# A change to a kernel

A Trainium2 kernel in raw Bass. Each change is traced through the code before it is run; then its result is given, and at the end why.

## The inputs

From the reference program:

~~~python
kernel_name = 'mk_perceiver_d1_seqx_r4_f0b60f'
~~~

The reference program's inputs, by name, type and shape:

~~~text
x: float32 [64, 32, 256]
ctx_768: float32 [64, 257, 192]
L0_xattn_Wq: float32 [256, 256]
L0_xattn_bq: float32 [256]
L0_xattn_Wk: float32 [192, 256]
L0_xattn_bk: float32 [256]
L0_xattn_Wv: float32 [192, 256]
L0_xattn_bv: float32 [256]
L0_xattn_Wo: float32 [256, 256]
L0_xattn_bo: float32 [256]
L0_attn_Wr: float32 [256, 2]
L0_attn_br: float32 [2]
L0_attn_step_bias: float32 [3]
L0_attn_ln1_g: float32 [256]
L0_attn_ln1_b: float32 [256]
L0_attn_ln2_g: float32 [256]
L0_attn_ln2_b: float32 [256]
L0_attn_ls1: float32 [256]
L0_attn_ls2: float32 [256]
L0_attn_Wqkv: float32 [256, 768]
L0_attn_Wout: float32 [256, 256]
L0_attn_Wgate: float32 [256, 256]
L0_attn_Win_ssm: float32 [256, 512]
L0_attn_conv_w: float32 [256, 1, 4]
L0_attn_conv_b: float32 [256]
L0_attn_Wout_ssm: float32 [256, 256]
L0_attn_Wg: float32 [256, 8]
L0_attn_W1: float32 [8, 256, 512]
L0_attn_W2: float32 [8, 512, 256]
L0_attn_W3: float32 [8, 256, 512]
L0_ffn_Wr: float32 [256, 8]
L0_ffn_br: float32 [8]
L0_ffn_W1: float32 [8, 256, 1024]
L0_ffn_b1: float32 [8, 1024]
L0_ffn_W2: float32 [8, 1024, 256]
L0_ffn_b2: float32 [8, 256]
~~~

## The kernel

This version passes the check below. Parts that the changes do not touch are left out, as marked.

~~~python
from contextlib import ExitStack
import numpy as np
import concourse.bass as bass
from concourse import mybir
F32 = mybir.dt.float32
I32 = mybir.dt.int32
U32 = mybir.dt.uint32
F32R = mybir.dt.float32r
ALU = mybir.AluOpType
ACT = mybir.ActivationFunctionType
AXX = mybir.AxisListType.X
P = 128
B, L, D = 64, 32, 256
S, DC = 257, 192
H, HD = 16, 16
N = B * L
# ... lines 17 to 85 left out
def rest_of_context(pool, o, b, par, slot):
    pool.wait_ge(o["ch_ready"], b * 2 + 2)
    pool.tensor_tensor(o["cs"][:, par, 1, :, 0:S], o["ctx"][:, slot, :, par, :], o["cs"][:, par, 0, :, 0:S],
                       ALU.subtract).then_inc(o["cr_ready"], 1)
def query_phase(nc, io, xs, qs, finite, o, xw, csum, eps, load_early):
    with ExitStack() as st:
        p = Mem(nc, st)
        ident = p.sb("qa_ident", [P, P])
# ... lines 94 to 120 left out
        def _(sp):
            for c in range(4):
                sp.dma_start(xs[:, 4 * c:4 * c + 4, :],
                             io["x"].rearrange("(t p) d -> p t d", p=P)[:, 4 * c:4 * c + 4, :]).then_inc(x_loaded[c], 16)
                if c == 1:
                    sp.dma_start(ident[:], io["c_ident"]).then_inc(w_loaded, 16)
# ... lines 127 to 132 left out
        def _(pool):
# ... lines 134 to 142 left out
            for n, (a, ws) in enumerate(((xw["Wk"], o["wks"]), (xw["Wv"], o["wvs"]))):
                pool.wait_ge(o["wh_ready"], 3 * n + 2)
                pool.tensor_tensor(ws[:, 1, :], a[:, 0, :], ws[:, 0, :], ALU.subtract).then_inc(o["wl_ready"], 1)
                pool.wait_ge(o["wl_ready"], 2 * n + 1)
                pool.tensor_tensor(ws[64:P, 2, :], a[64:P, 1, :], ws[64:P, 2, :], ALU.subtract).then_inc(o["wl_ready"], 1)
# ... lines 148 to 154 left out
        def _(dve):
# ... lines 156 to 166 left out
            def scales(h):
                g = slice(HT * h, HT * h + HT)
                dve.wait_ge(sqrt_ready, h + 1)
                rsqrt_refined(dve, rt[:, g], rs[:, g], tmp[:, g], step, 5 * h, ve[:, g])
            def rest(c):
                for h in range(2):
                    dve.wait_ge(q_stored, 2 * c + h + 1)
                    part = [qs[:, a, h, 512 * c:512 * c + 512] for a in range(2)]
                    dve.scalar_tensor_tensor(out=part[1], in0=qp[:, c % 2, h, :], scalar=bq[:, h:h + 1], in1=part[0],
                                             op0=ALU.add, op1=ALU.subtract,
                                             accum_out=finite[:, 2 * B + 2 * c + h:2 * B + 2 * c + h + 1]
                                             ).then_inc(rest_stored, 1)
            def normalise(c):
                if c >= 2:
                    dve.wait_ge(tp_ready, 2 * c - 2)
                for j in range(4):
                    t = 4 * c + j
                    dve.tensor_scalar(xn[:, c % 2, j, :], xs[:, t, :], mv[:, t, 0:1], rs[:, t:t + 1],
                                      ALU.subtract, ALU.mult).then_inc(xn_ready, 1)
# ... lines 186 to 212 left out
        def _(act):
            def root(h):
                g = slice(T // 2 * h, T // 2 * h + T // 2)
# ... lines 216 to 220 left out
            for c in range(4):
                if c == 1:
                    act.wait_ge(xw.loaded, xw.total)
                    for a, ws in ((xw["Wk"], o["wks"]), (xw["Wv"], o["wvs"])):
                        for k in range(2):
                            act.activation(ws[:, 2 * k, :], a[:, k, :], ACT.Copy).then_inc(o["wh_ready"], 1)
                        act.activation(ws[0:64, 3, :], a[0:64, 1, :], ACT.Copy).then_inc(o["wh_ready"], 1)
                if c == 2:
                    act.wait_ge(o["pad_ready"], 1)
                    act.activation(o["cs"][:, :, :, :, S].rearrange("p a b c -> p (a b c)"), o["pad"][:], ACT.Copy
                                   ).then_inc(o["ch_pad_ready"], 1)
                    act.wait_ge(o["ctx_loaded"][0], 48)
                    for b in range(2):
                        for k in range(2):
                            act.activation(o["cs"][:, b, 0, k, 0:S], o["ctx"][:, 0, k, b, :], ACT.Copy,
# ... lines 236 to 241 left out
        def _(pe):
            pe.wait_ge(w_loaded, 48)
            def turn(c):
# ... lines 245 to 247 left out
                for k in range(2):
                    for j in range(4):
                        mm = pe.transpose(tp[:, c % 2, k, P * j:P * j + P], xn[:, c % 2, j, P * k:P * k + P], ident[:])
# ... lines 251 to 279 left out
def cross_attention_phase(nc, io, w, xs, qs, oT, finite, csum, mean, vlx, o, load_late, retired):
    with ExitStack() as st:
# ... lines 282 to 284 left out
        ident, istack, mask64, maskj = w["c_ident"], w["c_istack"], w["c_mask64"], w["c_maskj"]
# ... lines 286 to 346 left out
        def static(b):
            return isinstance(b, int)
# ... lines 349 to 368 left out
        def _(pe):
            pe.wait_ge(w.loaded, w.total)
            def project_k(b, par):
# ... lines 372 to 374 left out
                for h in range(2):
# ... lines 376 to 380 left out
                    out, c = kvp[:, (par + h) % 2, 0:SE], slice(P * h, P * h + P)
# ... lines 382 to 398 left out
            def scores(b, par):
                pe.wait_ge(q_ready, b * 2 + 2)
                for h in range(2):
# ... lines 402 to 405 left out
                    for n, (a, c) in enumerate(((0, 0), (0, 1), (1, 0))):
                        for j in range(2):
                            rows = slice(64 * j, 64 * j + 64)
# ... lines 409 to 411 left out
            def turn(b, par, h):
                pe.wait_ge(exp_ready, b * 4 + (2 * h + 2))
                pe.wait_ge(pT_ready, b * 2 + h)
                for g in (2 * h, 2 * h + 1):
                    for t in range(2):
                        c = (2 * (g % 2) + t) * P
                        mm = pe.transpose(ptp[:, c:c + P], pr[:, par, g, P * t:P * t + P], ident[:])
# ... lines 419 to 478 left out
        def _(pool):
# ... lines 480 to 484 left out
            def groups(a):
                return a.rearrange("p (g c) -> p g c", g=G)
# ... lines 487 to 490 left out
            def last_value(b, par, vs):
# ... lines 492 to 497 left out
                pool.tensor_tensor(groups(tl[:]), groups(vb[:, vs, :]), spread(plast[:, par, :]),
                                   ALU.mult).then_inc(tl_ready, 1)
            def normalise(b, par):
# ... lines 501 to 507 left out
                pool.tensor_tensor(groups(on[:]), groups(ol[:]), spread(rinv[:, par, :]), ALU.mult).then_inc(on_ready, 1)
# ... lines 509 to 531 left out
        def _(act):
# ... lines 533 to 539 left out
            def high_context(b, par, slot):
                if static(b):
                    act.wait_ge(ctx_loaded[slot], 48 * (b // 4 + 1))
                elif par == 0:
# ... lines 544 to 546 left out
                for k in range(2):
                    act.activation(cs[:, par, 0, k, 0:S], ctx[:, slot, k, par, :], ACT.Copy,
# ... lines 549 to 554 left out
            def store_v(b, par, vs):
# ... lines 556 to 558 left out
                act.activation(v[:, vs, :, :, :, 0:32].rearrange("p t g j c -> p (t g j) c"),
                               kvp[:, par, :].rearrange("p (n c) -> p n c", c=32), ACT.Copy).then_inc(v_ready, 1)
# ... lines 561 to 575 left out
        def _(dve):
            dve.wait_ge(w.loaded, w.total)
            def rest_k(b, par, h):
                dve.wait_ge(kh_ready, b * 2 + h + 1)
                dve.scalar_tensor_tensor(out=kT[:, par, 1, h, :], in0=kvp[:, (par + h) % 2, 0:SE], scalar=bk[:, h:h + 1],
                                         in1=kT[:, par, 0, h, :], op0=ALU.add, op1=ALU.subtract,
# ... lines 582 to 659 left out
def constants():
    p = np.arange(P)
    return {
# ... lines 663 to 668 left out
        "c_route": np.concatenate([
            (p[:, None] < p) - 1.0, np.ones((P, P)), np.tile(p % T != 0, (P, 1)), np.tile(np.arange(E), (P, 1)),
            np.tile(CAP * np.arange(E), (P, 1)), np.tile(CAP * np.arange(1, E + 1), (P, 1)),
# ... lines 672 to 700 left out
def merge_phase(nc, w, rc, oT, finite, mean, xs, xin, nT, idle, base, base_written, base_added, load_early):
    with ExitStack() as st:
        p = Mem(nc, st)
        wo, g1, b1, ident, ones = w["Wo"], w["g1"], w["b1"], rc["ident"], rc["ones"]
# ... lines 705 to 761 left out
        def _(pe):
# ... lines 763 to 773 left out
            def turn(i):
# ... lines 775 to 778 left out
                for k in range(2):
                    for j in range(GT):
                        mm = pe.transpose(tp[:, i % 2, k, P * j:P * j + P], xh[:, GT * i + j, P * k:P * k + P], ident[:])
# ... lines 782 to 789 left out
        def _(dve):
# ... lines 791 to 812 left out
            def scales(h):
                dve.wait_ge(step, link.n)
                g = slice(HT * h, HT * h + HT)
# ... lines 816 to 825 left out
            def normalise(dst, a, t, ready):
                dve.tensor_scalar(dst[:, t, :], xs[:, t, :], mv[:, t, 0:1], rs[:, a, t:t + 1],
                                  ALU.subtract, ALU.mult).then_inc(ready, 1)
# ... lines 829 to 849 left out
        def _(act):
            def root(h):
                g = slice(HT * h, HT * h + HT)
# ... lines 853 to 891 left out
def state_space_phase(nc, w, nT, xb_, sg, r_all, base_added, load_early):
    with ExitStack() as st:
# ... lines 894 to 984 left out
        def _(act):
            act.wait_ge(w.loaded, w.total)
            def step(s, par):
                act.wait_ge(x_ready, s + 1)
                act.wait_ge(conv, s * 8)
                act.activation(xp[:, :, :, 3:], xb[:].rearrange("p h (b q) -> p h b q", q=L), ACT.Copy).then_inc(x_stored, 1)
# ... lines 991 to 1038 left out
def add_share(pool, base, share, i):
    g = slice(GT * i, GT * i + GT)
    return pool.dma_start(base[0:N, :].rearrange("(p t) d -> p t d", p=P)[:, g, :], share[:, g, :], accum_op=ALU.add)
def self_attention_weights(io, m, rc, mw):
    w = Early(m, "aw_")
    w.add("c_mask4", [P, 4], (whole, io["c_mask4"]))
    w.tensors.update(c_ident=rc["ident"], ls1=mw["ls1"])
# ... lines 1046 to 1048 left out
def self_attention_phase(nc, w, rc, nT, sg, r_all, alpha, xb, stats, idle, ws, base, base_added, retired):
    with ExitStack() as st:
        p = Mem(nc, st, clear=True)
        p.sems += retired
        ident, mask4 = w["c_ident"], w["c_mask4"]
# ... lines 1054 to 1087 left out
        def placed(j, par):
            rows = slice(L * j, L * j + L)
# ... lines 1090 to 1092 left out
        def _(pe):
            pe.wait_ge(w.loaded, w.total)
            pe.wait_ge(woutl_ready, 1)
            def step(t, par):
# ... lines 1097 to 1106 left out
                if there(t, 1):
# ... lines 1108 to 1111 left out
                    for g in range(G):
                        mm = pe.transpose(pb[:, g, :], es[:, 4 * g:4 * g + 4, :].rearrange("p h k -> p (h k)"), ident[:])
                    mm.then_inc(pt_ready, 1)
                if there(t, 0):
                    for h in range(2):
                        for b in range(4):
                            for r in range(2):
                                rows = slice(64 * r, 64 * r + 64)
# ... lines 1120 to 1187 left out
        def _(act):
# ... lines 1189 to 1195 left out
            def share(c):
                act.wait_ge(xb_ready, c + 1)
                act.activation(sg[:, bass.ds(c, 1), :].rearrange("p t c -> p (t c)"),
                               xb[:, bass.ds(c, 1), :].rearrange("p t c -> p (t c)"), ACT.Copy,
                               scale=ws[:, bass.ds(c, 1)]).then_inc(sg_ready, 1)
            def copy_rows(c):
                if there(c, 1):
                    act.wait_ge(v_ready, c)
                act.activation(nS[:], nT[:, :, bass.ds(c * P, P)], ACT.Copy).then_inc(nS_ready, 1)
            def store_queries_and_keys(c, par):
# ... lines 1206 to 1208 left out
                act.activation(qkT[:, par], qkb[:], ACT.Copy).then_inc(qk_stored, 1)
            def step(t, par):
                if there(t, 0):
# ... lines 1212 to 1214 left out
                    for j in range(3):
                        dst, src = placed(j, par)
                        act.activation(dst, src, ACT.Copy).then_inc(va_placed, 1)
                if there(t, -1):
                    store_queries_and_keys(t + 1, 1 - par)
                if there(t, 1):
# ... lines 1221 to 1223 left out
                    act.activation(pT[:], pb[:], ACT.Copy).then_inc(pT_stored, 1)
# ... lines 1225 to 1236 left out
        def _(dve):
# ... lines 1238 to 1248 left out
            link(dve.tensor_tensor(rem[:, 1, :], rem[:, 0, :], w1[:], ALU.subtract))
# ... lines 1250 to 1253 left out
            def step(t, par):
                if there(t, 0):
# ... lines 1256 to 1261 left out
                    dve.tensor_tensor(es[:].rearrange("p (r h) k -> p r h k", r=2), scores,
                                      mx[:].rearrange("p (r h) -> p r h", r=2).unsqueeze(3).to_broadcast([P, 2, H // 2, L]),
                                      ALU.subtract).then_inc(es_ready, 1)
# ... lines 1265 to 1290 left out
E = 8
F1 = 512
F2 = 1024
CAP = 2 * N // E
# ... lines 1295 to 1301 left out
def routing_constants(io, m):
    w = Early(m, "rc_")
    w.add("route", [P, sum(n for _, n in ROUTE)], (whole, io["c_route"]))
    at = 0
    for name, n in ROUTE:
        w.tensors[name] = w["route"][:, at:at + n]
        at += n
    w.add("ident", [P, P], (whole, io["c_ident"]))
# ... lines 1310 to 1351 left out
def first_router_phase(nc, io, rc, eps, x, stats, rows, xh, lg, share, base, base_added, rs, shift, xd_ready, xa_ready, rows_written,
                       top, sel, sel_ready):
    with ExitStack() as st:
        p = Mem(nc, st)
        ident, gb, iota, ones, wg = rc["ident"], rc["gb"], rc["iota"], rc["ones"], rc["Wg"]
# ... lines 1357 to 1400 left out
        def _(act):
            act.wait_ge(var_ready, 1)
            act.activation(rt[:], mv[:, :, 1], ACT.Sqrt, bias=eps[:, 0:1]).then_inc(sqrt_ready, 1)
            def store_turned(i, k):
                act.wait_ge(tp_ready, 2 * i + k + 1)
                act.activation(xT[:, i, k, :], tp[:, i % 2, k, :], ACT.Copy).then_inc(xT_ready, 1)
            def store_logits(i):
                act.wait_ge(lp_ready, i + 1)
                act.activation(lgT[:, i, :], lp[:, i % 2, 0:P], ACT.Copy).then_inc(lgT_ready, 1)
# ... lines 1410 to 1423 left out
        def _(pe):
            def turn(i):
                if i >= 2:
                    pe.wait_ge(xT_ready, 2 * i - 2)
                for k in range(2):
                    for j in range(GT):
                        mm = pe.transpose(tp[:, i % 2, k, P * j:P * j + P], x[:, GT * i + j, P * k:P * k + P], ident[:])
# ... lines 1431 to 1440 left out
            def turn_logits(i):
                pe.wait_ge(lgT_ready, i + 1)
                pe.transpose(lq[:, i // 2, P * (i % 2):P * (i % 2) + P], lgT[:, i, :], ident[:]).then_inc(lq_ready, 1)
# ... lines 1444 to 1463 left out
        def _(dve):
# ... lines 1465 to 1470 left out
            dve.sem_inc(var_ready, 1)
# ... lines 1472 to 1480 left out
            for t in range(GT):
                dve.tensor_scalar(xh[:, t, :], x[:, t, :], mv[:, t, 0:1], rs[:, t:t + 1],
                                  ALU.subtract, ALU.mult).then_inc(xd_ready, 1)
# ... lines 1484 to 1489 left out
def route_phase(nc, pre, rc, top, sel, sel_ready, weight, te, source, target, place_of, lg, capped, load, opening, early_work, scalar_work, gather,
                weight_ready=None, first=None):
    J, M2 = J2 if capped else J1, 2 * T
    with ExitStack() as st:
# ... lines 1494 to 1500 left out
        nt, tb, tx = sb("nt", [P, E]), sb("tb", [P, E]), sb("tx", [P, E])
# ... lines 1502 to 1531 left out
        def _(act):
# ... lines 1533 to 1544 left out
            act.activation(values[:, :, 0, :], in_tile[:], ACT.Copy, scale=p1[:, 0:1]).then_inc(v0_ready, 1)
# ... lines 1546 to 1562 left out
        def _(dve):
# ... lines 1564 to 1567 left out
            if capped:
                dve.tensor_tensor(z[:], top[:, :, 1], top[:, :, 0], ALU.subtract).then_inc(exp_in, 1)
# ... lines 1570 to 1573 left out
            else:
                dve.tensor_tensor(lg[:], lg[:], top[:, :, 0:1].to_broadcast([P, T, E]), ALU.subtract).then_inc(exp_in, 1)
                dve.tensor_tensor(z[:], top[:, :, 1], top[:, :, 0], ALU.subtract).then_inc(exp_in, 1)
# ... lines 1577 to 1588 left out
            else:
# ... lines 1590 to 1592 left out
                link(dve.tensor_tensor_scan(out=tb[:], data0=ones[:, 0:E], data1=nt[:], initial=0.0,
                                            op0=ALU.mult, op1=ALU.add))
                link(dve.tensor_tensor(tx[:], tb[:], nt[:], ALU.subtract))
# ... lines 1596 to 1610 left out
            for c in range(4):
                part = slice(T // 2 * c, T // 2 * c + T // 2)
                dve.tensor_tensor(at_slot[:, part], lows[:].unsqueeze(1).to_broadcast([P, T // 2, P]),
                                  place[:, part].unsqueeze(2).to_broadcast([P, T // 2, P]), ALU.is_equal).then_inc(at_ready, 1)
            if not capped:
                link(dve.tensor_tensor(ge[:], tiles[0:1, 0:J1].unsqueeze(2).to_broadcast([1, J1, E]),
                                       tb[0:1, :].unsqueeze(1).to_broadcast([1, J1, E]), ALU.is_ge))
# ... lines 1618 to 1652 left out
def first_experts_buffers(m, w13, w2, places):
    at = {name: m.nc.alloc_sbuf_tensor_at("e1_" + name, [P, n * E, F1], F32R, offset=offset)
          for (name, n), offset in zip((("w1h", 2), ("w3h", 2), ("w13l", 4)), places)}
    return {"w13": w13, "w2": w2, **at, "x": m.sb("e1_x", [P, 2, D]),
            "x_loaded": [m.sem(f"e1_x_loaded{i}") for i in range(2)], "w1h_ready": m.sem("e1_w1h_ready"),
            "w3h_ready": m.sem("e1_w3h_ready"), "w3l_ready": m.sem("e1_w3l_ready")}
def high_w1_of(act, b, e):
    act.activation(b["w1h"][:, 2 * e:2 * e + 2, :], b["w13"][:, 4 * e:4 * e + 2, :], ACT.Copy).then_inc(b["w1h_ready"], 1)
def high_w3_of(act, b, e):
    act.activation(b["w3h"][:, 2 * e:2 * e + 2, :], b["w13"][:, 4 * e + 2:4 * e + 4, :], ACT.Copy).then_inc(b["w3h_ready"], 1)
def rest_w3_of(dve, b, e):
    dve.wait_ge(b["w3h_ready"], e + 1)
    dve.tensor_tensor(b["w13l"][:, 4 * e + 2:4 * e + 4, :], b["w13"][:, 4 * e + 2:4 * e + 4, :], b["w3h"][:, 2 * e:2 * e + 2, :],
                      ALU.subtract).then_inc(b["w3l_ready"], 1)
# ... lines 1667 to 1670 left out
def first_experts_phase(nc, rc, rows, base, shares, source, target, place_of, te, b, weight, lg, ws):
    with ExitStack() as st:
# ... lines 1673 to 1676 left out
        ident, gb, ls2 = rc["ident"], rc["gb"], rc["ls2"]
        xT = p.sb("e1_xT", [P, 2, P])
        xTs = p.sb("e1_xTs", [P, 2, 2, 2, P], F32R)
        s = p.sb("e1_s", [P, F1])
        h = p.sb("e1_h", [P, F1])
        hTs = p.sb("e1_hTs", [P, 2, 4, P], F32R)
        y = p.sb("e1_y", [P, 2, D])
        tb = p.ps("e1_tb", [P, 2, P])
        ab = p.ps("e1_ab", [P, F1])
        bb = p.ps("e1_bb", [P, F1])
        hb = p.ps("e1_hb", [P, 4, P])
# ... lines 1688 to 1697 left out
        t_ready = p.sem("e1_t_ready")
        xT_ready = p.sem("e1_xT_ready")
        xh_ready = p.sem("e1_xh_ready")
        xl_ready = p.sem("e1_xl_ready")
# ... lines 1702 to 1707 left out
        h_ready = p.sem("e1_h_ready")
        ht_ready = p.sem("e1_ht_ready")
        hh_ready = p.sem("e1_hh_ready")
        hl_ready = p.sem("e1_hl_ready")
# ... lines 1712 to 1717 left out
        def static(j):
            return isinstance(j, int)
# ... lines 1720 to 1727 left out
        def _(pool):
# ... lines 1729 to 1732 left out
            for j in range(J1 + 1):
                if j + 2 < J1:
                    pool.wait_ge(t_ready, j + 1)
# ... lines 1736 to 1750 left out
        def _(pe):
            def loads_of(j, par):
                return 16 * (j // 2 + 1) if static(j) else j * 8 + (16 if par == 0 else 8)
            def turn_x(j, par):
                pe.wait_ge(x_loaded[par], loads_of(j, par))
                pe.wait_ge(xT_ready, j * 2)
                for k in range(2):
                    mm = pe.transpose(tb[:, k, :], x[:, par, P * k:P * k + P], ident[:])
                mm.then_inc(t_ready, 1)
            def hidden(bank, par, high, low, at):
                for k in range(2):
                    for a, part in PARTS:
                        w = high[:, bass.ds(at[0] + k, 1), :] if part == 0 else low[:, bass.ds(at[1] + k, 1), :]
                        mm = pe.matmul(bank[:], xTs[:, par, a, k, :], w.rearrange("p a f -> p (a f)"),
                                       start=(k == 0 and (a, part) == (0, 0)), stop=(k == 1 and part == 1))
                return mm
            def step(j, par):
                if there(j, 0):
                    e = pe.value_load(te[0:1, bass.ds(j, 1)], min_val=0, max_val=E - 1)
                    pe.wait_ge(xl_ready, j + 1)
# ... lines 1771 to 1774 left out
                if there(j, 1):
                    pe.wait_ge(h_ready, j)
                    pe.wait_ge(hl_ready, j - 1)
                    for f in range(4):
                        mm = pe.transpose(hb[:, f, :], h[:, P * f:P * f + P], ident[:])
# ... lines 1780 to 1782 left out
                if there(j, 0):
                    pe.wait_ge(h_ready, j)
# ... lines 1785 to 1787 left out
                if there(j, 1):
                    pe.wait_ge(hh_ready, j)
                    pe.wait_ge(hl_ready, j)
                    pe.wait_ge(y_ready, j - 1)
                    pe.wait_ge(w2l_ready, j)
                    for f in range(4):
                        for a, part in PARTS:
                            mm = pe.matmul(yb[:], hTs[:, a, f, :], w2s[:, 1 - par, part, f, :],
# ... lines 1796 to 1800 left out
        def _(act):
            def turn_x(j, par):
                act.wait_ge(t_ready, j + 1)
                act.wait_ge(xl_ready, j)
                for k in range(2):
                    act.activation(xT[:, k, :], tb[:, k, :], ACT.Identity,
# ... lines 1807 to 1810 left out
                act.activation(xTs[:, par, 0], xT[:], ACT.Copy).then_inc(xh_ready, 1)
            def high_w2(j, par):
# ... lines 1813 to 1815 left out
                act.activation(w2s[:, par, 0], w2[:, bass.ds(e * 4, 4), :], ACT.Copy).then_inc(w2h_ready, 1)
            def step(j, par):
                if there(j, 1):
                    act.wait_ge(ht_ready, j)
                    act.wait_ge(yb_ready, j - 1)
                    act.activation(hTs[:, 0], hb[:], ACT.Copy).then_inc(hh_ready, 1)
                if there(j, -1):
                    turn_x(j + 1, 1 - par)
                if there(j, 0):
                    act.wait_ge(a_ready, j + 1)
                    act.wait_ge(h_ready, j)
# ... lines 1827 to 1840 left out
        def _(dve):
# ... lines 1842 to 1849 left out
            def rest_w1(e):
                dve.wait_ge(w1h_ready, e + 1)
                dve.tensor_tensor(w13l[:, 4 * e:4 * e + 2, :], w13[:, 4 * e:4 * e + 2, :], w1h[:, 2 * e:2 * e + 2, :],
                                  ALU.subtract).then_inc(w1l_ready, 1)
            def rest_w2(j, par):
                e = dve.value_load(te[0:1, bass.ds(j, 1)], min_val=0, max_val=E - 1)
                dve.wait_ge(w2h_ready, j + 1)
                dve.tensor_tensor(w2s[:, par, 1], w2[:, bass.ds(e * 4, 4), :], w2s[:, par, 0], ALU.subtract).then_inc(w2l_ready, 1)
            def rest_x(j, par):
                dve.wait_ge(xh_ready, j + 1)
                dve.tensor_tensor(xTs[:, par, 1], xT[:], xTs[:, par, 0], ALU.subtract).then_inc(xl_ready, 1)
            def step(j, par):
                if there(j, 1):
                    dve.wait_ge(hh_ready, j)
                    dve.tensor_tensor(hTs[:, 1], hb[:], hTs[:, 0], ALU.subtract).then_inc(hl_ready, 1)
                if there(j, -1):
                    rest_x(j + 1, 1 - par)
                if there(j, 0):
# ... lines 1868 to 1871 left out
                    dve.tensor_tensor(h[:], bb[:], s[:], ALU.mult).then_inc(h_ready, 1)
# ... lines 1873 to 1895 left out
def second_router_phase(nc, io, rc, eps, base, x2, xh, xb, rs, shift, xh_ready, top, sel, sel_ready):
    with ExitStack() as st:
        p = Mem(nc, st)
        ident, iota, ones, raw, br = rc["ident"], rc["iota"], rc["ones"], rc["F_Wr"], rc["F_br"]
# ... lines 1900 to 1937 left out
        def _(act):
# ... lines 1939 to 1942 left out
            def normalise(i):
                normalise_rows(act, xh, x2, shift, rs, range(GT * i, GT * i + GT), xh_ready)
            def store_turned(i):
                if i >= 2:
                    act.wait_ge(lp_ready, i - 1)
                for k in range(2):
                    act.wait_ge(tp_ready, 2 * i + k + 1)
                    act.activation(xT[:, i % 2, k, :], tp[:, i % 2, k, :], ACT.Copy).then_inc(xT_ready, 1)
            def store_logits(i):
                act.wait_ge(lp_ready, i + 1)
                act.activation(lgT[:, i, :], lp[:, i % 2, 0:P], ACT.Copy).then_inc(lgT_ready, 1)
# ... lines 1954 to 1969 left out
        def _(pe):
            def turn(i):
# ... lines 1972 to 1974 left out
                for k in range(2):
                    for j in range(GT):
                        mm = pe.transpose(tp[:, i % 2, k, P * j:P * j + P], x2[:, GT * i + j, P * k:P * k + P], ident[:])
# ... lines 1978 to 1987 left out
            def turn_logits(i):
                pe.wait_ge(lgT_ready, i + 1)
                pe.transpose(lq[:, i // 2, P * (i % 2):P * (i % 2) + P], lgT[:, i, :], ident[:]).then_inc(lq_ready, 1)
# ... lines 1991 to 2009 left out
        def _(dve):
# ... lines 2011 to 2017 left out
            def variances(h):
# ... lines 2019 to 2023 left out
                dve.sem_inc(var_ready, 1)
                link(dve.tensor_scalar(ve[:, HT * h:HT * h + HT], mv[:, HT * h:HT * h + HT, 1], EPS, None, ALU.add))
            def scales(h):
                g = slice(HT * h, HT * h + HT)
# ... lines 2028 to 2053 left out
def second_experts_buffers(m):
    b = {"w": (m.sb("e2_w1", [P, 2, 2, F2]), m.sb("e2_w2", [P, 2, F2 // P, D])),
         "w1s": m.sb("e2_w1s", [P, 2, 2, F2], F32R), "w2s": m.sb("e2_w2s", [P, 2, 2, F2 // P, D], F32R),
         "x": m.sb("e2_x", [P, 2, CAP // P, D + 2])}
    for name in ("w_loaded", "x_loaded"):
        b[name] = [m.sem(f"e2_{name}{i}") for i in range(2)]
    b["first_loaded"] = [m.sem(f"e2_first_loaded{i}") for i in range(CAP // P)]
    for name in ("w1h_ready", "w2h_ready"):
        b[name] = m.sem("e2_" + name)
    return b
def split_first_weights(act, b, eps, spare):
    act.wait_ge(b["w_loaded"][0], 32)
    for k in range(2):
        act.activation(b["w1s"][:, 0, k, :], b["w"][0][:, 0, k, :], ACT.Copy).then_inc(b["w1h_ready"], 1)
    for c in range(2):
        m = slice(F2 // P // 2 * c, F2 // P // 2 * c + F2 // P // 2)
        act.activation(b["w2s"][:, 0, 0, m, :], b["w"][1][:, 0, m, :], ACT.Copy).then_inc(b["w2h_ready"], 1)
    act.activation(spare[:, 0:1], eps[:], ACT.Gelu)
def second_experts_phase(nc, io, rc, rows, x2, source, target, first, b):
    ST = CAP // P
    M = F2 // P
    HB = 4
    w, w_loaded = b["w"], b["w_loaded"]
    w1, w2 = w
    w1s, w2s, x, x_loaded, first_loaded, w1h_ready, w2h_ready = [b[n] for n in (
        "w1s", "w2s", "x", "x_loaded", "first_loaded", "w1h_ready", "w2h_ready")]
    ident, b1 = rc["ident"], rc["F_b1"]
    with ExitStack() as st:
        p = Mem(nc, st)
        b2 = p.sb("e2_b2", [P, 2, D])
        xTs = p.sb("e2_xTs", [P, 2, 2, CAP], F32R)
        h = p.sb("e2_h", [P, HB, CAP])
        hTs = p.sb("e2_hTs", [P, 2, M, CAP], F32R)
        y = p.sb("e2_y", [P, 2, ST, D])
        wt = p.sb("e2_wt", [P, 2, ST])
        ws = p.sb("e2_ws", [P, 2, ST])
        b2w = p.sb("e2_b2w", [P, 2, ST, D])
        tb = p.ps("e2_tb", [P, 2, CAP])
        hb = p.ps("e2_hb", [P, HB, CAP])
        yb = p.ps("e2_yb", [P, 2, 512])
        b_loaded = [p.sem(f"e2_b_loaded{i}") for i in range(2)]
        y_written = [p.sem(f"e2_y_written{i}") for i in range(2)]
        t_ready = p.sem("e2_t_ready")
        xh_ready = p.sem("e2_xh_ready")
        first_high = p.sem("e2_first_high")
        xl_ready = p.sem("e2_xl_ready")
        w1l_ready = p.sem("e2_w1l_ready")
        w2l_ready = p.sem("e2_w2l_ready")
        hb_ready = p.sem("e2_hb_ready")
        h_ready = p.sem("e2_h_ready")
        hh_ready = p.sem("e2_hh_ready")
        hl_ready = p.sem("e2_hl_ready")
        yb_ready = p.sem("e2_yb_ready")
        y_ready = p.sem("e2_y_ready")
        wt_ready = p.sem("e2_wt_ready")
        ws_ready = p.sem("e2_ws_ready")
        b2w_ready = p.sem("e2_b2w_ready")
        out_written = p.sem("e2_out_written")
        block = st.enter_context(nc.Block(no_gpsimd_drain=True))
        def experts(eng, step):
            for e in range(E):
                step(e, e % 2)
        def static(e):
            return isinstance(e, int)
        def uses(e, par, each):
            return each * (e // 2 + 1) if static(e) else e * (each // 2) + (each if par == 0 else each // 2)
        @block.sync
        def _(sp):
            def load(e, par):
                sp.dma_start(b2[:, par, :], io["F_b2"][bass.ds(e, 1), :].partition_broadcast(P).rearrange("p a d -> p (a d)")).then_inc(b_loaded[par], 16)
            for e in range(2):
                load(e, e)
            sp.wait_ge(t_ready, 2)
            load_second_experts(sp, io, w, w_loaded, 1, 1)
            sp.dma_start(io["out"].rearrange("(t p) d -> p t d", p=P), x2[:]).then_inc(out_written, 16)
            def step(e, par):
                if not static(e) or e + 2 < E:
                    sp.wait_ge(w2l_ready, e * 2 + 2)
                    sp.wait_ge(w2h_ready, e * 2 + 2)
                    load_second_experts(sp, io, w, w_loaded, e + 2, par)
                if not static(e) or e + 2 < E:
                    sp.wait_ge(y_ready, e * ST + ST)
# ... lines 2136 to 2150 stand in the diff
                    pe.wait_ge(xl_ready, e * 2)
                    for s in range(ST):
# ... lines 2153 to 2171 stand in the diff
                if not static(e) or e + 1 < E:
                    turn_x(e + 1, 1 - par)
                pe.wait_ge(w2h_ready, e * 2 + 2)
                pe.wait_ge(w2l_ready, e * 2 + 2)
                for s in range(ST):
                    if not (static(e) and e == 0 and s < 2):
# ... lines 2178 to 2185 stand in the diff
                    mm.then_inc(yb_ready, 1)
            turn_first()
            experts(pe, step)
        @block.scalar
# ... lines 2190 to 2197 stand in the diff
                if not (static(e) and e < 2):
                    act.wait_ge(yb_ready, e * ST - ST)
                for c in range(2):
                    m = slice(M // 2 * c, M // 2 * c + M // 2)
                    act.activation(w2s[:, par, 0, m, :], w2[:, par, m, :], ACT.Copy).then_inc(w2h_ready, 1)
            def scale_b2(e, par):
                act.wait_ge(b_loaded[par], uses(e, par, 16))
                act.wait_ge(ws_ready, e + 1)
                if not (static(e) and e < 2):
                    act.wait_ge(y_ready, e * ST - ST)
# ... lines 2208 to 2220 stand in the diff
                if not static(e) or e + 1 < E:
# ... lines 2222 to 2229 stand in the diff
            def gather(e, par):
                for s in range(ST):
                    i = e * ST + s
                    gather_rows(pool, x[:, par, s, :], rows, source[:, i:i + 1]).then_inc(x_loaded[par], 16)
            def scatter(e, par):
                if e >= 1:
                    pool.wait_ge(y_written[1 - par], 16 * ST * ((e - 1) // 2 + 1))
                for s in range(ST):
                    i = e * ST + s
                    pool.wait_ge(y_ready, i + 1)
                    add_rows_there(pool, io["out"], target[:, i:i + 1], y[:, par, s, :]).then_inc(y_written[par], 16)
            def choose_weights(e, par):
                if e == 0:
                    for s in range(ST):
                        pool.wait_ge(first_loaded[s], 16)
                else:
                    pool.wait_ge(x_loaded[par], uses(e, par, 16 * ST) - (16 * ST if par == 0 else 0))
                if e >= 1:
                    pool.wait_ge(ws_ready, e)
                for c in range(2):
                    pool.tensor_tensor(wt[:, c, :], x[:, par, :, D + c], first[:, c, e * ST:e * ST + ST], ALU.mult).then_inc(wt_ready, 1)
                pool.wait_ge(wt_ready, e * 2 + 2)
                pool.tensor_tensor(ws[:, par, :], wt[:, 0, :], wt[:, 1, :], ALU.add).then_inc(ws_ready, 1)
            def step(e, par):
                if e >= 1:
                    scatter(e - 1, 1 - par)
                if e + 2 < E:
                    pool.wait_ge(t_ready, e * 2 + 2)
                    pool.wait_ge(ws_ready, e + 1)
                    gather(e + 2, par)
                if e + 1 < E:
                    choose_weights(e + 1, 1 - par)
            gather(1, 1)
            choose_weights(0, 0)
            pool.wait_ge(out_written, 16)
            for e in range(E):
                step(e, e % 2)
            scatter(E - 1, 1)
            for c in range(2):
                pool.wait_ge(y_written[c], 16 * ST * E // 2)
        @block.vector
        def _(dve):
            def rest_w1(e, par):
                for k in range(2):
                    dve.wait_ge(w1h_ready, e * 2 + (k + 1))
                    dve.tensor_tensor(w1s[:, 1, k, :], w1[:, par, k, :], w1s[:, 0, k, :], ALU.subtract).then_inc(w1l_ready, 1)
            def rest_w2(e, par):
                for c in range(2):
                    m = slice(M // 2 * c, M // 2 * c + M // 2)
# ... lines 2279 to 2293 stand in the diff
                for k in range(2):
                    dve.wait_ge(xh_ready, e * 2 + (k + 1))
                    dve.tensor_tensor(xTs[:, 1, k, :], tb[:, k, :], xTs[:, 0, k, :], ALU.subtract).then_inc(xl_ready, 1)
# ... lines 2297 to 2307 stand in the diff
                    dve.wait_ge(y_written[par], uses(e, par, 16 * ST) - 16 * ST)
                for s in range(ST):
                    dve.wait_ge(yb_ready, e * ST + (s + 1))
                    dve.wait_ge(b2w_ready, e * ST + (s + 1))
                    dve.scalar_tensor_tensor(out=y[:, par, s, :], in0=yb[:, s % 2, 0:D], scalar=ws[:, par, s:s + 1],
                                             in1=b2w[:, par, s, :], op0=ALU.mult, op1=ALU.add).then_inc(y_ready, 1)
                    if s == 0 and (not static(e) or e + 1 < E):
                        rest_w1(e + 1, 1 - par)
                    if s == 1 and (not static(e) or e + 1 < E):
                        rest_w2(e + 1, 1 - par)
            rest_w1(0, 0)
            rest_w2(0, 0)
            split_first()
            experts(dve, step)
def next_place(nc):
    return -(-nc.sbuf_base // 32) * 32
def build_program(nc, io):
    with ExitStack() as st:
        m = Mem(nc, st)
        rows1 = nc.dram_tensor("rows1", (N, D), F32, kind="Internal").ap()
        rows2 = nc.dram_tensor("rows2", (N, D + 2), F32, kind="Internal").ap()
        shares = nc.dram_tensor("shares", (2 * N, 1), F32, kind="Internal").ap()
        vlx = nc.dram_tensor("vlx", (B, 4, D), F32, kind="Internal").ap()
        base = nc.dram_tensor("base", (N + P, D), F32, kind="Internal").ap()
        w_loaded = m.sem("w_loaded")
        rows2_written = m.sem("rows2_written")
        base_written = [m.sem(f"base_written{i}") for i in range(NG)]
        base_added = m.sem("base_added")
        weight1 = m.sb("weight1", [P, T, 2])
        ws = m.sb("ws", [P, T])
        lg1 = m.sb("lg1", [P, T, E])
        eps = m.sb("eps", [P, 1])
        te = m.sb("te", [1, J1], I32)
        r_all = m.sb("r_all", [P, T, 2])
        alpha = m.sb("alpha", [P, T])
        stats = m.sb("stats", [P, T, 6])
        rs2, shift2 = [stats[:].rearrange("p t s -> p (t s)")[:, T * i:T * i + T] for i in range(2)]
        weight2_ready, xh2_ready = m.sem("weight2_ready"), m.sem("xh2_ready")
        at_xs_oT = next_place(nc)
        xs_oT = m.sb("xs_oT", [P, T * D + T * (D + 2)])
        xs = xs_oT[:, 0:T * D].rearrange("p (t d) -> p t d", d=D)
        oT = xs_oT[:, T * D:2 * T * D].rearrange("p (k n) -> p k n", k=2)
        xh2 = xs_oT[:, T * D:].rearrange("p (t d) -> p t d", d=D + 2)
        rc = routing_constants(io, m)
        top = m.sb("top", [P, T, 8])
        sel = m.sb("sel", [P, 3, T, E])
        sel_ready = [m.sem(f"sel_ready{i}") for i in range(2)]
        with ExitStack() as s0:
            m0 = Mem(nc, s0)
            finite = m0.sb("finite", [P, 2 * B + 8])
            csum = m0.sb("csum", [P, 2, B])
            mean = m0.sb("mean", [P, 2, B])
            mw = merge_weights(io, m0)
            with ExitStack() as s1:
                m1 = Mem(nc, s1)
                qs = m1.sb("qs", [P, 2, 2, N], F32R)
                xw = cross_attention_weights(io, m1)
                mo = Mem(nc, s1)
                opening = cross_attention_opening(mo)
                retired = query_phase(nc, io, xs, qs, finite, opening, xw, csum, eps, xw.load)
                cross_attention_phase(nc, io, xw, xs, qs, oT, finite, csum, mean, vlx, opening, lambda sp: (mw.load(sp), rc.load(sp)), retired + mo.sems)
            at_nT_xb = next_place(nc)
            nT_xb = m0.sb("nT_xb", [P, 2, T * D])
            nT = nT_xb[:, 0, :].rearrange("p (k n) -> p k n", k=2)
            xb = nT_xb[:, 1, :].rearrange("p (t d) -> p t d", d=D)
            at_w13 = next_place(nc)
            w13 = m0.sb("w13", [P, E * 4, F1])
            w2 = m0.sb("w2", [P, E * 4, D])
            def load_experts(sp):
                for e in range(E):
                    for c, name in enumerate(("W1", "W3")):
                        sp.dma_start(w13[:, 4 * e + 2 * c:4 * e + 2 * c + 2, :],
                                     io[name][e].rearrange("(k p) f -> p k f", p=P)).then_inc(w_loaded, 16)
                    sp.dma_start(w2[:, 4 * e:4 * e + 4, :],
                                 io["W2"][e].rearrange("(k p) d -> p k d", p=P)).then_inc(w_loaded, 16)
            sg = oT[:].rearrange("p k (t c) -> p (k t) c", c=D)
            with ExitStack() as s2:
                m2 = Mem(nc, s2)
                aw = self_attention_weights(io, m2, rc, mw)
                with ExitStack() as s3:
# ... lines 2388 to 2434 left out
        def second_rows(pool):
            pool.wait_ge(rows2_written, 16 * NG)
            for s in range(CAP // P):
# ... lines 2438 to 2478 left out
~~~

## The check

Each version is built for the chip and then run in the instruction-level simulator with its race detector on. The run must end, and the outputs must be finite and agree with the reference within bounds. A version can fail by a data race, a semaphore race, a deadlock, NaN or inf, wrong values, a read of memory that it has not written, or a refusal by the build. The simulator fills memory that was never written with NaN and refuses most reads of bytes that still belong to an earlier tile.

## Change 1, to the kernel above

~~~diff
--- before.py
+++ after.py
@@ -2136,15 +2136,20 @@
                     load(e + 2, par)
             experts(sp, step)
         PARTS = ((0, 0), (0, 1), (1, 0))
+        HALF = CAP // 2
+        def groups(e):
+            return [(n, n % M, slice(HALF * (n // M), HALF * (n // M) + HALF)) for n in range(2 * M)] if e == 0 else [
+                (M + e * M + f, f, slice(0, CAP)) for f in range(M)]
         @block.tensor
         def _(pe):
             def turn_first():
                 for s in range(ST):
                     pe.wait_ge(first_loaded[s], 16)
                     for k in range(2):
-                        mm = pe.transpose(tb[:, k, P * s:P * s + P], x[:, 0, s, P * k:P * k + P], ident[:])
-                        if s == ST - 1:
-                            mm.then_inc(t_ready, 1)
+                        at = HALF * k + P * (s % 2)
+                        mm = pe.transpose(tb[:, s // 2, at:at + P], x[:, 0, s, P * k:P * k + P], ident[:])
+                    if s % 2 == 1:
+                        mm.then_inc(t_ready, 1)
             def turn_x(e, par):
                 pe.wait_ge(x_loaded[par], uses(e, par, 16 * ST) - (16 * ST if par == 0 else 0))
                 for k in range(2):
@@ -2153,19 +2158,20 @@
                         mm = pe.transpose(tb[:, k, P * s:P * s + P], x[:, par, s, P * k:P * k + P], ident[:])
                     mm.then_inc(t_ready, 1)
             def step(e, par):
-                pe.wait_ge(xh_ready, e * 2 + 2)
-                pe.wait_ge(xl_ready, e * 2 + 2)
+                if e >= 1:
+                    pe.wait_ge(xh_ready, e * 2 + 2)
+                    pe.wait_ge(xl_ready, e * 2 + 2)
                 pe.wait_ge(w1h_ready, e * 2 + 2)
                 pe.wait_ge(w1l_ready, e * 2 + 2)
-                for f in range(M):
-                    if f >= HB:
-                        pe.wait_ge(h_ready, e * M + (f - HB + 1))
-                    elif not (static(e) and e == 0):
-                        pe.wait_ge(h_ready, e * M)
+                for g, f, cols in groups(e):
+                    if e == 0 and f == 0:
+                        pe.wait_ge(xl_ready, g // M + 1)
+                    if g >= HB:
+                        pe.wait_ge(h_ready, g - HB + 1)
                     n = 0
                     for k in range(2):
                         for a, b in PARTS:
-                            mm = pe.matmul(hb[:, f % HB, :], w1s[:, a, k, P * f:P * f + P], xTs[:, b, k, :],
+                            mm = pe.matmul(hb[:, f % HB, 0:cols.stop - cols.start], w1s[:, a, k, P * f:P * f + P], xTs[:, b, k, cols],
                                            start=(n == 0), stop=(n == 5))
                             n += 1
                     mm.then_inc(hb_ready, 1)
@@ -2178,8 +2184,11 @@
                         pe.wait_ge(y_ready, e * ST + (s - 1))
                     for f in range(M):
                         if s == 0:
-                            pe.wait_ge(hh_ready, e * M + (f + 1))
-                            pe.wait_ge(hl_ready, e * M + (f + 1))
+                            pe.wait_ge(hh_ready, groups(e)[f][0] + 1)
+                            pe.wait_ge(hl_ready, groups(e)[f][0] + 1)
+                        if e == 0 and s == ST // 2:
+                            pe.wait_ge(hh_ready, M + f + 1)
+                            pe.wait_ge(hl_ready, M + f + 1)
                         for a, b in PARTS:
                             mm = pe.matmul(yb[:, s % 2, 0:D], hTs[:, a, f, P * s:P * s + P], w2s[:, par, b, f, :],
                                            start=(f == 0 and (a, b) == (0, 0)), stop=(f == M - 1 and a == 1))
@@ -2190,8 +2199,8 @@
         def _(act):
             def high_w1(e, par):
                 act.wait_ge(w_loaded[par], uses(e, par, 32))
-                if not (static(e) and e == 0):
-                    act.wait_ge(hb_ready, e * M)
+                if e >= 1:
+                    act.wait_ge(hb_ready, M + e * M)
                 for k in range(2):
                     act.activation(w1s[:, 0, k, :], w1[:, par, k, :], ACT.Copy).then_inc(w1h_ready, 1)
             def high_w2(e, par):
@@ -2208,13 +2217,12 @@
                 for s in range(ST):
                     act.activation(b2w[:, par, s, :], b2[:, par, :], ACT.Copy, scale=ws[:, par, s:s + 1]).then_inc(b2w_ready, 1)
             def step(e, par):
-                for f in range(M):
-                    act.wait_ge(hb_ready, e * M + (f + 1))
-                    if f >= HB:
-                        act.wait_ge(hl_ready, e * M + (f - HB + 1))
-                    elif not (static(e) and e == 0):
-                        act.wait_ge(hl_ready, e * M + (f - HB + 1))
-                    act.activation(h[:, f % HB, :], hb[:, f % HB, :], ACT.Gelu,
+                for g, f, cols in groups(e):
+                    act.wait_ge(hb_ready, g + 1)
+                    if g >= HB:
+                        act.wait_ge(hl_ready, g - HB + 1)
+                    n = cols.stop - cols.start
+                    act.activation(h[:, f % HB, 0:n], hb[:, f % HB, 0:n], ACT.Gelu,
                                    bias=b1[:, bass.ds(e, 1), f:f + 1].rearrange("p a b -> p (a b)")).then_inc(h_ready, 1)
                 if static(e) and e == 0:
                     scale_b2(0, 0)
@@ -2222,8 +2230,10 @@
                     high_w1(e + 1, 1 - par)
                     high_w2(e + 1, 1 - par)
                     scale_b2(e + 1, 1 - par)
-            act.wait_ge(t_ready, 2)
-            act.activation(xTs[:, 0, 1, :], tb[:, 1, :], ACT.Copy).then_inc(first_high, 1)
+            for c in range(2):
+                half = slice(HALF * c, HALF * c + HALF)
+                act.wait_ge(t_ready, c + 1)
+                act.activation(xTs[:, 0, :, half], tb[:, c, :].rearrange("p (k n) -> p k n", k=2), ACT.Copy).then_inc(first_high, 1)
             experts(act, step)
         @block.gpsimd
         def _(pool):
@@ -2279,15 +2289,14 @@
                     dve.wait_ge(w2h_ready, e * 2 + (c + 1))
                     dve.tensor_tensor(w2s[:, par, 1, m, :], w2[:, par, m, :], w2s[:, par, 0, m, :], ALU.subtract).then_inc(w2l_ready, 1)
             def split_first():
-                dve.wait_ge(t_ready, 1)
-                dve.tensor_copy(xTs[:, 0, 0, :], tb[:, 0, :]).then_inc(xh_ready, 1)
-                dve.wait_ge(xh_ready, 1)
-                dve.tensor_tensor(xTs[:, 1, 0, :], tb[:, 0, :], xTs[:, 0, 0, :], ALU.subtract).then_inc(xl_ready, 1)
-                dve.wait_ge(first_high, 1)
-                dve.tensor_tensor(xTs[:, 1, 1, :], tb[:, 1, :], xTs[:, 0, 1, :], ALU.subtract).then_inc(xl_ready, 1)
-                dve.sem_inc(xh_ready, 1)
+                for c in range(2):
+                    half = slice(HALF * c, HALF * c + HALF)
+                    dve.wait_ge(first_high, c + 1)
+                    dve.tensor_tensor(xTs[:, 1, :, half], tb[:, c, :].rearrange("p (k n) -> p k n", k=2), xTs[:, 0, :, half],
+                                      ALU.subtract).then_inc(xl_ready, 1)
+                dve.sem_inc(xh_ready, 2)
             def split_x(e, par):
-                dve.wait_ge(hb_ready, e * M)
+                dve.wait_ge(hb_ready, M + e * M)
                 for k in range(2):
                     dve.wait_ge(t_ready, e * 2 + (k + 1))
                     dve.tensor_copy(xTs[:, 0, k, :], tb[:, k, :]).then_inc(xh_ready, 1)
@@ -2297,11 +2306,12 @@
             def step(e, par):
                 if not (static(e) and e == 0):
                     dve.wait_ge(yb_ready, e * ST)
-                for f in range(M):
-                    dve.wait_ge(h_ready, e * M + (f + 1))
-                    dve.tensor_copy(hTs[:, 0, f, :], h[:, f % HB, :]).then_inc(hh_ready, 1)
-                    dve.wait_ge(hh_ready, e * M + (f + 1))
-                    dve.tensor_tensor(hTs[:, 1, f, :], h[:, f % HB, :], hTs[:, 0, f, :], ALU.subtract).then_inc(hl_ready, 1)
+                for g, f, cols in groups(e):
+                    n = cols.stop - cols.start
+                    dve.wait_ge(h_ready, g + 1)
+                    dve.tensor_copy(hTs[:, 0, f, cols], h[:, f % HB, 0:n]).then_inc(hh_ready, 1)
+                    dve.wait_ge(hh_ready, g + 1)
+                    dve.tensor_tensor(hTs[:, 1, f, cols], h[:, f % HB, 0:n], hTs[:, 0, f, cols], ALU.subtract).then_inc(hl_ready, 1)
                 if not static(e) or e + 1 < E:
                     split_x(e + 1, 1 - par)
                 if not (static(e) and e < 2):
~~~

### Trace

1. The diff, in order.
- `HALF`, `groups(e)`: new numbering g, tile f and columns.
- `turn_first`: layout of `tb`, place of the `t_ready` increments.
- PE `step`: waits on `xh_ready`, `xl_ready`, `h_ready`; width of `hb` and of the `xTs` columns.
- PE second product: waits on `hh_ready`, `hl_ready`.
- ACT `high_w1`: threshold of `hb_ready`.
- ACT `step`: `hb_ready`, `hl_ready`, width of `h`.
- ACT opening: two copies into `xTs[:, 0]`, `first_high` now reaches 2.
- DVE `split_first`, `split_x`, `step`: `first_high`, `xl_ready`, `xh_ready`, `hTs` columns.

2. Numbers. N = 2048 and E = 8 give CAP = 512, ST = 4, M = 8, HB = 4, HALF = 256. `groups(0)` yields g = 0..15, f = g % 8, columns 0:256 for g < 8 and 256:512 after. `groups(1)` yields 16..23, `groups(7)` yields 72 - 8 = 64 + f, that is 64..71. The numbers run without a gap, so one increment per group keeps each semaphore equal to g + 1.

3. `turn_first`. For s = 0, 1 the targets in `tb[:, 0]` are columns 0, 256 and 128, 384; for s = 2, 3 the same in `tb[:, 1]`. Each `tb[:, i]` is 512 fp32 = one 2 KiB bank. Bank c therefore holds, for k = 0 then 1, the 256 rows of half c. `rearrange("p (k n) -> p k n", k=2)` reads k stride 256, matching `xTs[:, 0, :, half]` of shape [P, 2, 256]. The layout agrees.
`t_ready` goes to 1 after s = 1 and 2 after s = 3. The Trainium skill's tensor engine page says matmuls complete in program order, so the increment on the last transpose covers the earlier ones. The sync queue's `t_ready` 2 and pool's `e * 2 + 2` at e = 0 still mean that all of `x[:, 0]` has been turned.

4. Do PE, ACT and DVE meet in one `tb` bank? PE writes bank 1 while ACT, after `t_ready` 1, reads bank 0. ACT reads bank 1 only after `t_ready` 2. DVE reads bank c after `first_high` c + 1, when ACT is done with that bank; ACT then works in the other. The next PE writer is `turn_x(1)`, behind `pe.wait_ge(xl_ready, e * 2)` = 2, both subtractions finished. Bank × quadrant exclusion, as the skill's PSUM page requires, is kept by these waits.

5. Does PE at e = 0 lose the high part with the removed `xh_ready` wait? At g = 0 it waits `xl_ready` 1, at g = 8 `xl_ready` 2. DVE's c-th increment follows its wait on `first_high` c + 1, which ACT raises on completing the high columns of that half for both k. So `xl_ready` c + 1 carries high and low of half c. Groups 1..7 read only half 0. Every byte read has its writer first.

6. `xh_ready`. Formerly one copy increment and a `sem_inc` of 1; now `dve.sem_inc(xh_ready, 2)`. No printed wait at or below 2 remains in the new text: PE waits it for e >= 1 at 4 and up, `split_x(1)` at 3 and 4. Both need the 2 plus DVE's later copies. All increments are DVE's, and the `sem_inc` stands before the copies on its queue, so no other set of increments meets those values. The count 2 is an immediate on a sequencer instruction of a kind already used with 1; no printed line limits it. The skill's summary speaks of compute semaphores rising by 1, but the argument here is a plain semaphore operation, which leaves a little doubt about the builder.

7. `hb` ring. g and g - 4 share bank f % 4, because M is a multiple of HB, also across 0:256 to 256:512 and across experts (g = 16 meets g = 12). PE waits `h_ready` g - 3, the Gelu read of group g - 4. Trip g = 4 waits 1; g = 8 waits 5; g = 71 waits 68. ACT on bank f while PE fills the next bank never shares. The product writes `hb[:, f % 4, 0:256]`, and ACT reads 0:n with n = 256: no stale columns. `start` clears the whole bank's bits, harmless as only one group is open in it.

8. `h` ring. ACT waits `hl_ready` g - 3, so DVE's second read of slot g - 4 is finished. DVE waits `h_ready` g + 1, then `hh_ready` g + 1 before its own dependent subtract. Slots agree.

9. `hTs` on the PE side. At s = 0, e = 0 the thresholds are f + 1: half 0 of tile f, covering rows 0..255, used by s = 0 and 1. At s = 2 the waits become 9 + f, half 1 of tile f; s = 3 follows in order. For e = 1, s = 0 they are 17 + f, the sole group for that f. Could DVE overwrite `hTs` early? `dve.wait_ge(yb_ready, e * ST)` still precedes the groups for e >= 1.

10. Reuse of `xTs` and `w1s`. `split_x(1)` waits `hb_ready` 16 and `high_w1(1)` waits 16: all sixteen groups of expert 0 have completed. For e = 2 both wait 24, the end of group 23. `rest_w1(1)` follows `w1h_ready` 3, which follows that wait. The old threshold 8 would have been too small, and it has been raised in both places.

11. Can a cycle form? DVE runs `rest_w1(0)`, `rest_w2(0)`, `split_first`, then groups. PE g = 0..15 needs `h_ready` up to 12, ACT needs `hl_ready` up to 12, DVE follows ACT: a ring of four moving forward. PE issues `turn_x(1)` before the second products, so DVE's `split_x(1)` receives `t_ready` 3 and 4 without needing `yb`. ACT's `high_w1(1)` needs 16, which PE reaches unaided after the ring. `scale_b2(0, 0)` precedes it on ACT and depends on pool's `choose_weights(0, 0)` alone, issued up front. PE's y waits are on DVE's stores, which follow `split_x`. Nothing waits backwards.

12. Operand legality. ACT reads PSUM fp32 and writes F32R in SBUF; DVE takes one PSUM input and one SBUF input. `xTs[:, b, k, cols]` is contiguous, 256 wide, and the output matches. No buffer is added, so space is unchanged.

13. Weighing. The riskiest new access is PE's read of ACT-written `xTs[:, 0, :, half]` with no direct wait on ACT; DVE's `dve.wait_ge(first_high, c + 1)` ahead of the `xl_ready` increment closes it. The `hb_ready` thresholds and the half-1 waits also hold. No fault was found, and the forecast is a pass.

Verdict before the run: it passes the check (chance of passing: 91 in 100).

### Result

The version passed the check.

## Why change 1 passed

A near version failed with a data race:

~~~text
PsumBankConflict: PSUM bank conflict (core 0): PE WRITE(e2_tb) and the earlier DVE READ(e2_tb) both use PSUM bank 0, partitions 0-31, and nothing orders them: the earlier instruction is DVE instruction #1662 and engine PE is only synchronized with DVE instructions through #1657.
Prior Instruction I-23639 : DVE TensorCopy wait:S[e2_t_ready]>=1 out=[dt.float32r@e2_xTs_set:[[2048, 128], [1, 256]]] in=[dt.float32@e2_tb_set:[[1024, 128], [1, 256]]]  update:S[e2_xh_ready]++1
[cut]
~~~

From that version to this one:

~~~diff
--- before.py
+++ after.py
@@ -2147,5 +2147,6 @@
                     pe.wait_ge(first_loaded[s], 16)
                     for k in range(2):
-                        mm = pe.transpose(tb[:, k, P * s:P * s + P], x[:, 0, s, P * k:P * k + P], ident[:])
+                        at = HALF * k + P * (s % 2)
+                        mm = pe.transpose(tb[:, s // 2, at:at + P], x[:, 0, s, P * k:P * k + P], ident[:])
                     if s % 2 == 1:
                         mm.then_inc(t_ready, 1)
@@ -2165,5 +2166,4 @@
                 for g, f, cols in groups(e):
                     if e == 0 and f == 0:
-                        pe.wait_ge(xh_ready, g // M + 1)
                         pe.wait_ge(xl_ready, g // M + 1)
                     if g >= HB:
@@ -2234,5 +2234,5 @@
                 half = slice(HALF * c, HALF * c + HALF)
                 act.wait_ge(t_ready, c + 1)
-                act.activation(xTs[:, 0, 1, half], tb[:, 1, half], ACT.Copy).then_inc(first_high, 1)
+                act.activation(xTs[:, 0, :, half], tb[:, c, :].rearrange("p (k n) -> p k n", k=2), ACT.Copy).then_inc(first_high, 1)
             experts(act, step)
         @block.gpsimd
@@ -2292,9 +2292,8 @@
                 for c in range(2):
                     half = slice(HALF * c, HALF * c + HALF)
-                    dve.wait_ge(t_ready, c + 1)
-                    dve.tensor_copy(xTs[:, 0, 0, half], tb[:, 0, half]).then_inc(xh_ready, 1)
-                    dve.wait_ge(xh_ready, c + 1)
                     dve.wait_ge(first_high, c + 1)
-                    dve.tensor_tensor(xTs[:, 1, :, half], tb[:, :, half], xTs[:, 0, :, half], ALU.subtract).then_inc(xl_ready, 1)
+                    dve.tensor_tensor(xTs[:, 1, :, half], tb[:, c, :].rearrange("p (k n) -> p k n", k=2), xTs[:, 0, :, half],
+                                      ALU.subtract).then_inc(xl_ready, 1)
+                dve.sem_inc(xh_ready, 2)
             def split_x(e, par):
                 dve.wait_ge(hb_ready, M + e * M)
~~~

The place most easily broken is the opening split of `tb`. Once it proceeds by row halves, PE still transposes half 1 while half 0 is being read. The PSUM page's rule is that two engines may not touch one bank × quadrant at once, whatever the columns.

In the near version `tb[:, k, P * s:P * s + P]` puts both halves of a k in bank k. After s = 1 raises `t_ready` to 1, DVE's `dve.tensor_copy(xTs[:, 0, 0, half], tb[:, 0, half])` reads bank 0 while PE's s = 2 and 3 transposes write bank 0. The message names this pair: PE WRITE(e2_tb), DVE TensorCopy waiting `e2_t_ready>=1`, bank 0.

This version writes `tb[:, s // 2, at:at + P]`, so half c fills bank c alone. Its readers, ACT's copy of `tb[:, c, :]` after `act.wait_ge(t_ready, c + 1)` and DVE's subtraction after `dve.wait_ge(first_high, c + 1)`, start once PE has finished that bank. The `first_high` wait also keeps ACT and DVE out of one bank together, and gives PE's single `xl_ready` wait cover for the high part. In the kernel before the change, `t_ready` rose only at s = ST - 1, so each bank was complete before any read.

On a chip. No chip run of this version is shown, and a pass in the simulator leaves that open.

The trace in hindsight. The forecast was right. Steps 3 and 4 decided it: step 3 showed that half c occupies bank c, step 4 that PE, ACT and DVE never share one.

One clause of step 11 is false: `scale_b2(0, 0)` does not depend on `choose_weights(0, 0)` alone, because it also waits `act.wait_ge(b_loaded[par], uses(e, par, 16))`. The sync queue issues that load before any of its waits, so the step's conclusion that no cycle forms stands. The other steps hold.

The pass settles the doubt in step 6: `dve.sem_inc(xh_ready, 2)` is accepted by the build and the race detector. Step 13 named the high-part read as riskiest, whereas the near version broke on the bank sharing that step 4 closed.

To carry over. When a PSUM hand-off is split so that a reader starts while PE still writes later pieces, check that each piece fills its own bank; disjoint columns of one bank do not separate two engines.
